# A change to a kernel

A Trainium2 kernel in raw Bass. Each change is traced through the code before it is run; then its result is given, and at the end why.

## The inputs

The reference program's inputs, by name, type and shape:

~~~text
L0_attn_x: float32 [4, 512, 1024]
L0_ffn_W_base: float32 [1024, 1024]
L0_ffn_b_base: float32 [1024]
L0_ffn_W_gate: float32 [8, 1024]
L0_ffn_A: float32 [8, 16, 1024]
L0_ffn_B: float32 [8, 1024, 16]
L1_attn_wq_a: float32 [256, 1024]
L1_attn_q_a_ln_w: float32 [256]
L1_attn_wq_b: float32 [4096, 256]
L1_attn_wkv_a: float32 [128, 1024]
L1_attn_kv_a_ln_w: float32 [64]
L1_attn_wkv_b: float32 [6144, 64]
L1_attn_wo: float32 [1024, 4096]
L1_ffn_W: float32 [1024, 1024]
L1_ffn_b: float32 [1024]
L1_ffn_A: float32 [8, 16, 1024]
L1_ffn_B: float32 [8, 1024, 16]
L1_ffn_router_W: float32 [8, 1024]
L1_ffn_router_b: float32 [8]
~~~

## The kernel

This version passes the check below. Parts that the changes do not touch are left out, as marked.

~~~python
import math
from contextlib import ExitStack
import numpy as np
import concourse.bass as bass
from concourse import mybir
F = mybir.dt.float32
R = mybir.dt.float32r
H16 = mybir.dt.float16
BF = mybir.dt.bfloat16
U32 = mybir.dt.uint32
ALU = mybir.AluOpType
ACT = mybir.ActivationFunctionType
AX = mybir.AxisListType
NT = 16
D = 1024
KD = 8
# ... lines 17 to 21 left out
C_ID, C_COS, C_SIN, C_MEAN, C_MASK, C_SEL, C_IOTA, C_N = 0, 128, 384, 640, 1152, 1280, 1288, 1296
# ... lines 23 to 25 left out
class Queue:
    def __init__(self, sem):
        self.sem, self.ops, self.key = sem, [], 0
    def put(self, fn, toks, tok=None):
# ... lines 30 to 33 left out
    def do(self, fn, *toks):
        return self.put(fn, toks, Token(self.sem))
    def run(self, fn, *toks):
        self.put(fn, toks)
    def dma(self, out, in_, slot, *toks):
        slot.n += 16
        self.put(lambda e, s=slot.sem: e.dma_start(out, in_).then_inc(s, 16), toks)
        return Token(slot.sem, slot.n)
# ... lines 42 to 44 left out
        for _, _, _, tok in self.ops:
# ... lines 46 to 48 left out
    def issue(self, e):
        seen = {}
        def wait(toks):
            for tok in toks:
                if isinstance(tok, (list, tuple)):
                    wait(tok)
                elif tok is not None and seen.get(id(tok.sem), 0) < tok.val:
                    seen[id(tok.sem)] = tok.val
                    e.wait_ge(tok.sem, tok.val)
        for _, toks, fn, tok in self.ops:
# ... lines 59 to 68 left out
class Phase:
    def __init__(self, nc, name):
        self.nc, self.name, self.ctx, self.k = nc, name, ExitStack(), 0
        self.pe, self.act, self.dve, self.pool, self.sp = [
            Queue(self.ctx.enter_context(nc.semaphore(f"{name}_{e}"))) for e in ("pe", "act", "dve", "pool", "sp")]
    def sb(self, name, shape, dt=F):
        return self.ctx.enter_context(self.nc.sbuf_tensor(f"{self.name}_{name}", shape, dt))
    def bank(self, name, dt=F):
        n = 512 if dt == F else 1024
        return self.ctx.enter_context(self.nc.psum_tensor(f"{self.name}_{name}", [128, n], dt))
    def slot(self):
        self.k += 1
        return Slot(self.ctx.enter_context(self.nc.semaphore(f"{self.name}_s{self.k}")))
# ... lines 82 to 91 left out
class Ring:
    def __init__(self, bufs):
        self.bufs, self.i, self.free = bufs, -1, [[] for _ in bufs]
    def next(self):
        self.i = (self.i + 1) % len(self.bufs)
        return self.i, self.bufs[self.i], self.free[self.i]
# ... lines 98 to 100 left out
def mm3(q, out, a, b, start, stop, *toks, sig=False, **kw):
    mm(q, out, a[0], b[0], start, False, *toks, **kw)
    mm(q, out, a[0], b[1], False, False, **kw)
    return mm(q, out, a[1], b[0], False, stop, sig=sig, **kw)
def f(ap):
    return ap.bitcast(F)
class Norm:
    def __init__(self, ph, n, half):
        self.ph, self.half = ph, half
        self.st = Ring([ph.sb(f"st{i}", [128, 2, 6]) for i in range(n)])
        self.mv = Ring([ph.sb(f"mv{i}", [128, 4]) for i in range(n)])
    def stats(self, x, *toks):
        ph = self.ph
        _, st, _ = self.st.next()
        i, mv, free = self.mv.next()
# ... lines 116 to 118 left out
        t = ph.pool.do(lambda e: e.tensor_scalar(mv[:, 2:3], mv[:, 1:2], 1e-5, None, ALU.add), t)
        t = ph.pool.do(lambda e: e.tensor_tensor(mv[:, 3:4], mv[:, 2:3], self.half, ALU.pow), t)
# ... lines 121 to 126 left out
        self.mv.free[i] = [t]
        return t
    def apply(self, h, x, s, *toks):
        i, mv, t = s
        t = self.ph.dve.do(lambda e: e.tensor_scalar(h, x, mv[:, 0:1], mv[:, 3:4], ALU.subtract, ALU.mult), t, *toks)
        self.mv.free[i] = [t]
        return t
def layers(nc, a, out):
    root = ExitStack()
    with root:
        def sb(name, shape, dt=F):
# ... lines 138 to 144 stand in the diff
        maskb = sb("maskb", [128, 128], BF)
        half = sb("half", [128, 1])
        ident = cst[:, C_ID:C_ID + 128]
        xb = sb("xb", [128, NT, D])
        g = dict(nc=nc, a=a, out=out, wbd=wbd, mwd=mwd, otd=otd, cst=cst, vec=vec, identb=identb, maskb=maskb,
                 half=half[:, 0:1], ident=ident, xb=xb)
        first(**g)
        lora_layer(0, **g)
        with ExitStack() as mid:
            def m(name, shape, dt=F):
# ... lines 155 to 160 stand in the diff
        out_projection(**g)
        lora_layer(1, **g)
def first(nc, a, wbd, mwd, cst, vec, identb, maskb, half, ident, xb, **_):
    ph = Phase(nc, "A")
    pe, act, dve, pool, sp = ph.pe, ph.act, ph.dve, ph.pool, ph.sp
    s_c = ph.slot()
    sp.dma(cst[:, :], a["cst"], s_c)
    t_cst = sp.dma(vec[:, :], a["vec"], s_c)
    t_half = pool.do(lambda e: e.memset(half, -0.5))
    act.do(lambda e: e.activation(identb[:, :], ident, ACT.Copy), t_cst)
    act.do(lambda e: e.activation(maskb[:, :], cst[:, C_MASK:C_MASK + 128], ACT.Copy))
    hT = ph.sb("hT", [128, KD, 2048])
    xs = [ph.slot() for _ in range(4)]
    hb = Ring([ph.sb(f"h{i}", [128, D]) for i in range(2)])
    tr = Ring([ph.bank(f"tr{i}") for i in range(2)])
    ob = Ring([ph.bank(f"ob{i}") for i in range(2)])
    mb_ = [ph.bank(f"m{i}") for i in range(2)]
    wb_ = [ph.bank(f"w{i}") for i in range(2)]
    norm = Norm(ph, 3, half)
    t_x = []
    for i in range(4):
        t_x.append(sp.dma(xb[:, 4 * i:4 * i + 4, :], a["x"][512 * i:512 * i + 512, :].rearrange("(t p) d -> p t d", p=128), xs[i]))
# ... lines 183 to 185 left out
    s_g, s_v = ph.slot(), ph.slot()
    t_wv = sp.dma(wv[:, :, :], a["wv"], s_v)
# ... lines 188 to 192 left out
    free = dict(wqn=[], mb=[[], []], wb=[[], []])
# ... lines 194 to 198 left out
    def load_wo(kt):
        i, w, fr = wo.next()
        loaded[kt] = (i, w, sp.dma(w[:, :, :], a["wo"][256 * kt:256 * kt + 256, :].rearrange("(h j) d -> j h d", j=128), s_wo[i], fr))
    def absorbed(G):
        t_in = loaded["g"]
        done = []
# ... lines 205 to 210 left out
        for k in range(2):
            n, o, fr = bst.next()
# ... lines 213 to 219 left out
        for hf in range(2):
# ... lines 221 to 227 left out
        wo.free[i] = [t]
# ... lines 229 to 236 left out
    def apply(t):
        i, h, fr = hb.next()
# ... lines 239 to 242 left out
    for t in range(NT):
# ... lines 244 to 248 left out
        for q in range(2):
            b, ps, fb = tr.next()
            for k in range(4):
                tt = mm(pe, ps[:, 128 * k:128 * k + 128], h[:, 128 * (4 * q + k):128 * (4 * q + k) + 128], ident, True, True,
                        ta, fb, t_cst, sig=(k == 3), is_transpose=True)
            dst = hT[:, 4 * q:4 * q + 4, 128 * t:128 * t + 128]
# ... lines 255 to 258 left out
        hb.free[i] = [tt]
# ... lines 260 to 266 left out
    junk.free = [[hb.free[0]]]
# ... lines 268 to 270 left out
    acr.free = [[], [hb.free[1]]]
    SC = 1.0 / (512.0 ** 0.5)
    xv = xb[:, :, :].rearrange("p (n c) d -> p n c d", n=4)
    def scores(j, n, m, toks):
# ... lines 275 to 278 left out
        else:
            i, jk, fr = junk.next()
# ... lines 281 to 319 left out
        b, ps, fb = ob.next()
# ... lines 321 to 326 left out
        dst = xv[:, :, c, 128 * j:128 * j + 128]
        src = ps[:, :].rearrange("p (n c) -> p n c", n=4)
        ob.free[b] = [dve.do(lambda e, d=dst, s=src: e.tensor_tensor(d, s, d, ALU.add), t)]
# ... lines 330 to 336 left out
        toks = []
# ... lines 338 to 344 left out
    kt = 3
    for j in range(KD):
        toks = []
# ... lines 348 to 361 left out
    sp.wait([s.all() for s in s_bst + s_mst])
    ph.end()
def lora_layer(L, nc, a, out, cst, vec, half, ident, xb, **_):
    ph = Phase(nc, f"F{L}")
    pe, act, dve, pool, sp = ph.pe, ph.act, ph.dve, ph.pool, ph.sp
    WT = [ph.sb("wh", [128, KD, W0N], R), ph.sb("wl", [128, KD, W0N], R)]
    BT = [ph.sb("bh", [128, D], R), ph.sb("bl", [128, D], R)]
    bias = ph.sb("bias", [128, D])
    raw = Ring([ph.sb(f"raw{i}", [128, 4, 392]) for i in range(2)])
# ... lines 371 to 374 left out
    landed, t_w = [], {}
    def load_part(n):
        c, q = parts[n]
        i, r, fr = raw.next()
        if c < 3:
            c0, w = CH[c]
            td = sp.dma(r[:, :, 0:w], w_v[:, 4 * q:4 * q + 4, c0:c0 + w], s_raw[i], fr)
        else:
            td = sp.dma(r[:, 0:4, 0:256], a[f"B{L}"].rearrange("p (q n) -> p q n", q=4), s_raw[i], fr)
        landed.append((i, r, td))
    def split_part(n):
        c, q = parts[n]
        i, r, td = landed[n]
        if c < 3:
            c0, w = CH[c]
            src = r[:, :, 0:w]
            hi, lo = [x[:, 4 * q:4 * q + 4, c0:c0 + w] for x in WT]
        else:
            src = r[:, 0:4, 0:256]
            hi, lo = [x[:, :].rearrange("p (q n) -> p q n", q=4) for x in BT]
        t1 = act.do(lambda e: e.activation(hi, src, ACT.Copy), td)
        t2 = dve.do(lambda e: e.tensor_tensor(lo, src, f(hi), ALU.subtract), t1)
        raw.free[i] = [t2]
        t_w[c, q] = [t1, t2]
        if n + 2 < len(parts):
            load_part(n + 2)
# ... lines 401 to 404 left out
    hT = Ring([(ph.sb(f"hTh{i}", [128, KD, 128], R), ph.sb(f"hTl{i}", [128, KD, 128], R)) for i in range(2)])
    tr = Ring([ph.bank(f"tr{i}") for i in range(2)])
    ob = Ring([[ph.bank(f"o{i}{c}") for c in range(3)] for i in range(2)])
# ... lines 408 to 413 left out
    st, ht, res = {}, {}, {}
# ... lines 415 to 417 left out
    def s1(t):
        i, h, fr = hb.next()
        ta = norm.apply(h[:, :], xb[:, t, :], st[t], fr)
        tb = pool.do(lambda e: e.tensor_tensor(xb[:, t, :], xb[:, t, :], bias[:, :], ALU.add), ta, t_bias)
        hs[t] = (i, h, ta, tb)
    def s2(t):
        i, h, ta, tb = hs[t]
        n, (hi, lo), fh = hT.next()
        done = []
        for q in range(2):
            b, ps, fb = tr.next()
            for k in range(4):
                tt = mm(pe, ps[:, 128 * k:128 * k + 128], h[:, 128 * (4 * q + k):128 * (4 * q + k) + 128], ident, True, True,
                        ta, fb, sig=(k == 3), is_transpose=True)
            src = ps[:, :].rearrange("p (k c) -> p k c", k=4)
            t1 = act.do(lambda e, q=q, s=src: e.activation(hi[:, 4 * q:4 * q + 4, :], s, ACT.Copy), tt, fh)
            t2 = dve.do(lambda e, q=q, s=src: e.tensor_tensor(lo[:, 4 * q:4 * q + 4, :], s, f(hi[:, 4 * q:4 * q + 4, :]), ALU.subtract), t1, fh)
            tr.free[b] = [t2]
            done.append([t1, t2])
        hb.free[i] = [tt]
        ht[t] = (n, hi, lo, done, tb)
    def turn(src, scale, tok, fr_scale=()):
        n, (hi, lo), fh = hwT.next()
        b, ps, fb = tr.next()
        tt = mm(pe, ps[:, 0:128], src, ident, True, True, tok, fb, sig=True, is_transpose=True)
        t1 = act.do(lambda e: e.activation(hi[:, :], ps[:, 0:128], ACT.Copy), tt, fh)
        t2 = dve.do(lambda e: e.tensor_tensor(lo[:, :], ps[:, 0:128], f(hi[:, :]), ALU.subtract), t1, fh)
        tr.free[b] = [t2]
        return n, hi, lo, [t1, t2], tt
    def chunk(t, banks, c, fo):
        n, hi, lo, done, _ = ht[t]
        c0, w = CH[c]
        for k in range(KD):
            tk = mm3(pe, banks[c][:, 0:w], (hi[:, k, :], lo[:, k, :]), (WT[0][:, k, c0:c0 + w], WT[1][:, k, c0:c0 + w]),
                     k == 0, k == KD - 1, done[k // 4], t_w[c, k // 4], fo, sig=(k == KD - 1))
        return tk
    def gate(t, banks, tk):
        si, s, fs = sm.next()
        _, ix, _ = mi.next()
        t_ = dve.do(lambda e: e.tensor_copy(s[:, 0:8], banks[0][:, 0:8]), tk, fs)
        t_ = dve.do(lambda e: e.max(s[:, 8:16], s[:, 0:8]), t_)
        tx = dve.do(lambda e: e.max_index(ix[:, :], s[:, 8:16], s[:, 0:8]), t_)
        t_ = dve.do(lambda e: e.tensor_tensor(s[:, 16:17], s[:, 9:10], s[:, 8:9], ALU.subtract), t_)
        te = act.do(lambda e: e.activation(s[:, 17:18], s[:, 16:17], ACT.Exp), t_)
        tf = dve.do(lambda e: e.tensor_copy(s[:, 18:20], ix[:, 0:2]), tx)
        t_ = dve.do(lambda e: e.tensor_scalar(s[:, 20:21], s[:, 17:18], 1.0, None, ALU.add), te)
        t_ = dve.do(lambda e: e.reciprocal(s[:, 21:22], s[:, 20:21]), t_)
        t2 = dve.do(lambda e: e.tensor_tensor(s[:, 22:23], s[:, 17:18], s[:, 21:22], ALU.mult), t_)
        io = cst[:, C_IOTA:C_IOTA + 8]
        t3 = dve.do(lambda e: e.tensor_scalar(s[:, 24:32], io, s[:, 18:19], s[:, 21:22], ALU.is_equal, ALU.mult), tf, t_)
        t4 = dve.do(lambda e: e.tensor_scalar(s[:, 32:40], io, s[:, 19:20], s[:, 22:23], ALU.is_equal, ALU.mult), t2)
        t5 = dve.do(lambda e: e.tensor_tensor(s[:, 40:48], s[:, 24:32], s[:, 32:40], ALU.add), t3, t4)
        wi, w, fw = hw.next()
        rb = s[:, 40:48].unsqueeze(2).to_broadcast([128, 8, 16])
        t6 = dve.do(lambda e: e.tensor_tensor(w[:, :].rearrange("p (e r) -> p e r", e=8),
                                              banks[0][:, 8:136].rearrange("p (e r) -> p e r", e=8), rb, ALU.mult), t5, fw)
        sm.free[si] = [t6]
        return wi, w, t6
    def finish(t, o, banks, toks, extra):
        last = []
        for c, (b0, w) in enumerate([(136, 256), (0, 384), (0, 384)]):
            x0 = [0, 256, 640][c]
            dst = xb[:, t, x0:x0 + w]
            last.append(dve.do(lambda e, c=c, b0=b0, w=w, d=dst: e.tensor_tensor(d, banks[c][:, b0:b0 + w], d, ALU.add), toks[c], extra))
        return last
    def adapt(t, o, banks, g, tw, tb):
        wi, w, t6 = g
        n, hi, lo, tt, tfree = tw
        hw.free[wi] = [tfree]
        toks = []
        for c, (b0, wd) in enumerate([(136, 256), (0, 384), (0, 384)]):
            x0 = [0, 256, 640][c]
            toks.append(mm3(pe, banks[c][:, b0:b0 + wd], (hi[:, :], lo[:, :]), (BT[0][:, x0:x0 + wd], BT[1][:, x0:x0 + wd]),
                            False, True, tt, t_w[3, 0], t6, sig=True, skip_group_check=True))
        hwT.free[n] = [toks[2]]
        ob.free[o] = finish(t, o, banks, toks, tb)
    def begin():
        for t in range(3):
            s0(t)
# ... lines 497 to 532 stand in the diff
    lg = ph.sb("lg", [128, 4, 8])
# ... lines 534 to 560 stand in the diff
        for i in range(4):
            tk = mm(pe, ps[:, 0:8], cst[:, C_MEAN + 128 * i:C_MEAN + 128 * i + 128], lg[:, i, :], i == 0, i == 3,
                    res[4 * b + i][0], fb, sig=(i == 3))
        free["lg"] = [tk]
        t_ = dve.do(lambda e: e.tensor_tensor(rt[:, 0:8], ps[:, 0:8], vec[:, 8:16], ALU.add), tk, free["rt"])
        tr.free[bi] = [t_]
        t_ = dve.do(lambda e: e.tensor_reduce(rt[:, 8:9], rt[:, 0:8], AX.X, ALU.max, negate=True), t_)
        t_ = act.do(lambda e: e.activation(rt[:, 16:24], rt[:, 0:8], ACT.Exp, bias=rt[:, 8:9], accum_out=rt[:, 9:10]), t_)
        t1 = dve.do(lambda e: e.reciprocal(rt[:, 10:11], rt[:, 9:10]), t_)
        t2 = dve.do(lambda e: e.tensor_tensor_reduce(rt[:, 24:32], rt[:, 16:24], cst[:, C_SEL:C_SEL + 8], 1.0, 0.0,
                                                     ALU.mult, ALU.add, rt[:, 11:12]), t_)
        t_r = dve.do(lambda e: e.tensor_scalar(rt[:, 12:13], rt[:, 11:12], rt[:, 10:11], 2.0, ALU.mult, ALU.mult), t1, t2)
        lastr = []
        for i in range(4):
            t = 4 * b + i
            n, (hi, lo), fh = hwT.next()
            k, ps, fb = tr.next()
            tt = mm(pe, ps[:, 0:128], ta_[:, i, :], ident, True, True, res[t][1], fb, sig=True, is_transpose=True)
            t1 = act.do(lambda e, hi=hi, ps=ps: e.activation(hi[:, :], ps[:, 0:128], ACT.Copy, scale=rt[:, 12:13]), tt, fh, t_r)
            t2 = dve.do(lambda e, hi=hi, lo=lo, ps=ps: e.scalar_tensor_tensor(lo[:, :], ps[:, 0:128], rt[:, 12:13], f(hi[:, :]),
                                                                              ALU.mult, ALU.subtract), t1, fh)
            tr.free[k] = [t2]
            for c in range(2):
                k, ps, fb = tr.next()
                tk = mm3(pe, ps[:, :], (hi[:, :], lo[:, :]), (BT[0][:, 512 * c:512 * c + 512], BT[1][:, 512 * c:512 * c + 512]),
                         True, True, t1, t2, fb, t_w[3, 0], sig=True)
                dst = xb[:, t, 512 * c:512 * c + 512]
                td = dve.do(lambda e, d=dst, ps=ps: e.tensor_tensor(d, ps[:, :], d, ALU.add), tk, res[t][2])
                tr.free[k] = [td]
            hwT.free[n] = [tk]
            free["ta"] = [tt]
# ... lines 592 to 604 stand in the diff
    WT = [ph.sb("wh", [128, KD, WN], R), ph.sb("wl", [128, KD, WN], R)]
    raw = ph.sb("raw", [128, KD, WN])
    s_w = [ph.slot() for _ in range(4)]
    t_w = []
    def split_part(n):
        k = 2 * n
        td = sp.dma(raw[:, k:k + 2, :], a["wa"].rearrange("(k p) n -> p k n", p=128)[:, k:k + 2, :], s_w[n])
        t1 = act.do(lambda e: e.activation(WT[0][:, k:k + 2, :], raw[:, k:k + 2, :], ACT.Copy), td)
        t2 = dve.do(lambda e: e.tensor_tensor(WT[1][:, k:k + 2, :], raw[:, k:k + 2, :], f(WT[0][:, k:k + 2, :]), ALU.subtract), t1)
        t_w.extend([[t1, t2]] * 2)
    hb = Ring([ph.sb(f"h{i}", [128, D]) for i in range(2)])
    hT = Ring([(ph.sb(f"hTh{i}", [128, KD, 128], R), ph.sb(f"hTl{i}", [128, KD, 128], R)) for i in range(2)])
    tr = Ring([ph.bank(f"tr{i}") for i in range(3)])
    ob = Ring([ph.bank(f"o{i}") for i in range(2)])
    t3 = Ring([ph.bank(f"t3{i}") for i in range(2)])
    norm = Norm(ph, 3, half)
    ss = Ring([ph.sb(f"ss{i}", [128, 8]) for i in range(2)])
# ... lines 622 to 624 left out
    st, ht, res = {}, {}, {}
    def s0(t):
        st[t] = norm.stats(xb[:, t, :])
    hs = {}
    def s1(t):
        i, h, fr = hb.next()
        hs[t] = (i, h, norm.apply_act(h[:, :], xb[:, t, :], st[t], fr))
    def s1t(t):
        i, h, ta = hs[t]
        n, (hi, lo), fh = hT.next()
        done = []
        for q in range(2):
            b, ps, fb = tr.next()
            for k in range(4):
                tt = mm(pe, ps[:, 128 * k:128 * k + 128], h[:, 128 * (4 * q + k):128 * (4 * q + k) + 128], ident, True, True,
                        ta, fb, sig=(k == 3), is_transpose=True)
            src = ps[:, :].rearrange("p (k c) -> p k c", k=4)
# ... lines 642 to 658 stand in the diff
        si, s, fs = ss.next()
        t1 = act.do(lambda e: e.activation(junk[:, 0:256], ps[:, 0:256], ACT.Square, accum_out=s[:, 0:1]), tk, fs, prev["j"])
        t2 = act.do(lambda e: e.activation(junk[:, 0:64], ps[:, 256:320], ACT.Square, accum_out=s[:, 1:2]), t1)
        prev["j"] = t2
        sq = t2
        t1 = pool.do(lambda e: e.tensor_scalar(s[:, 2:3], s[:, 0:1], 1.0 / 256, 1e-6, ALU.mult, ALU.add), t1)
        t2 = pool.do(lambda e: e.tensor_scalar(s[:, 3:4], s[:, 1:2], 1.0 / 64, 1e-6, ALU.mult, ALU.add), t2)
        t3_ = pool.do(lambda e: e.tensor_tensor(s[:, 4:6], s[:, 2:4], half.to_broadcast([128, 2]), ALU.pow), t1, t2)
        i, q, fq = qk.next()
        mi, m, _ = tm.next()
        b4 = t % 4
        cos, sin = cst[:, C_COS + 64 * b4:C_COS + 64 * b4 + 64], cst[:, C_SIN + 64 * b4:C_SIN + 64 * b4 + 64]
# ... lines 671 to 673 left out
        r4 = dve.do(lambda e: e.tensor_tensor(q[:, 320:384], q[:, 320:384], m[:, :], ALU.add), r1, r2, r3)
        n1 = dve.do(lambda e: e.tensor_scalar(q[:, 0:256], ps[:, 0:256], s[:, 4:5], None, ALU.mult), t3_, fq)
        n2 = dve.do(lambda e: e.tensor_scalar(q[:, 256:320], ps[:, 256:320], s[:, 5:6], None, ALU.mult))
        ob.free[o] = [n2, prev["j"]]
        ss.free[si] = [n2]
        v1 = act.do(lambda e: e.activation(v[0][:, t, :], q[:, 256:320], ACT.Copy), n2)
        v2 = dve.do(lambda e: e.tensor_tensor(v[1][:, t, :], q[:, 256:320], v[0][:, t, :], ALU.subtract), v1)
        posts[t] = (i, q, v2, [n1, n2, r4])
    posts = {}
    def s4(t):
        i, q, v2, ready = posts[t]
        b, p3, fb = t3.next()
        for c in range(3):
            tt = mm(pe, p3[:, 128 * c:128 * c + 128], q[:, 128 * c:128 * c + 128], ident, True, True, ready, fb,
                    sig=(c == 2), is_transpose=True)
        qk.free[i] = [tt, v2]
        parts = []
        for c in range(3):
            hi, lo = [(qT[j][:, c, 128 * t:128 * t + 128] if c < 2 else kT[j][:, 128 * t:128 * t + 128]) for j in range(2)]
            parts.append((hi, lo, vec[:, [0, 1, 3][c]:[0, 1, 3][c] + 1], p3[:, 128 * c:128 * c + 128]))
        for hi, lo, w, src in parts:
            t1 = act.do(lambda e, hi=hi, w=w, src=src: e.activation(hi, src, ACT.Copy, scale=w), tt)
        for hi, lo, w, src in parts:
            t2 = dve.do(lambda e, hi=hi, lo=lo, w=w, src=src: e.scalar_tensor_tensor(lo, src, w, f(hi), ALU.mult, ALU.subtract), t1)
        t3.free[b] = [t2]
    s0(0)
    s0(1)
    s1(0)
    for n in range(4):
        split_part(n)
        if n == 1:
# ... lines 705 to 733 stand in the diff
    QT = Ring([(ph.sb(f"QTh{i}", [128, 512], R), ph.sb(f"QTl{i}", [128, 512], R)) for i in range(2)])
    P = Ring([ph.sb(f"P{i}", [128, 4, 512]) for i in range(2)])
# ... lines 736 to 742 stand in the diff
    PTb = Ring([ph.bank(f"PT{i}") for i in range(BANKS[2])])
    Ob = Ring([ph.bank(f"O{i}") for i in range(BANKS[3])]) if BANKS[3] else qb
    POFF = [0, 512, 896, 1152]
    units = [(g, b, h) for g in range(8) for b in range(4) for h in range(4)]
    wt, qd, st = {}, {}, {}
    raws = {"free": []}
    def load_w(g):
        sp.dma(wraw[:, :, 0:256], wbd[g, :, :, :], s_wb, raws["free"])
        raws[g] = sp.dma(wraw[:, :, 256:512], a["wpe"][g], s_wb)
    def split_w(g, k):
        if k == 0:
            i, w, fr = wb.next()
            wt[g] = (i, w, [], fr)
        i, w, tw, fr = wt[g]
        t1 = pool.do(lambda e: e.tensor_copy(w[0][:, k, :], wraw[:, k, :]), raws[g], fr)
        tw.append(pool.do(lambda e: e.tensor_tensor(w[1][:, k, :], wraw[:, k, :], f(w[0][:, k, :]), ALU.subtract), t1))
# ... lines 759 to 767 stand in the diff
            if (b, tt) in ((2, 0), (2, 2)):
                split_w(g + 1, tt // 2)
        wi, w, tw, _ = wt[g]
        if tt == 0:
            i, q, fq = qs.next()
            qd[g, b] = [i, q, fq, []]
        i, q, fq, toks = qd[g, b]
        bi, ps, fb = qb.next()
        tok = 128 * (4 * b + tt)
        for k in range(2):
            tk = mm3(pe, ps[:, :], (qT[0][:, k, tok:tok + 128], qT[1][:, k, tok:tok + 128]), (w[0][:, k, :], w[1][:, k, :]),
                     k == 0, k == 1, tw, fb, sig=(k == 1))
        if (b, tt) == (3, 3):
            wb.free[wi] = [tk]
# ... lines 782 to 784 left out
        _, m, _ = t2b.next()
# ... lines 786 to 788 left out
        cos, sin = cst[:, C_COS + 64 * tt:C_COS + 64 * tt + 64], cst[:, C_SIN + 64 * tt:C_SIN + 64 * tt + 64]
        t0 = act.do(lambda e: e.activation(qv[:, :, 0:64], pn, ACT.Copy, scale=QSCALE), tk, fq)
        t1 = dve.do(lambda e: e.tensor_tensor(qv[:, :, 64:128], pp, bc(cos, 64), ALU.mult), t0, fq)
        t2 = dve.do(lambda e: e.tensor_tensor(m[:, :, 0:32], pp[:, :, 32:64], bc(sin[:, 0:32], 32), ALU.mult), tk, fm)
        t3 = dve.do(lambda e: e.tensor_tensor(m[:, :, 32:64], pp[:, :, 0:32], bc(sin[:, 32:64], 32), ALU.mult), tk)
        t4 = pool.do(lambda e: e.tensor_tensor(qv[:, :, 64:128], qv[:, :, 64:128], m[:, :, :], ALU.add), t1, t2, t3)
        t2b.free[mi] = [t4]
        qb.free[bi] = [t0, t3]
        toks += [t0, t4]
    def turn_q(u):
        g, b, h = units[u]
        i, q, _, toks = qd[g, b]
        n, (hi, lo), fh = QT.next()
        bi, ps, fb = qb.next()
# ... lines 803 to 806 left out
        t1 = act.do(lambda e: e.activation(hi[:, :], ps[:, :], ACT.Copy), tk, fh)
        t2 = dve.do(lambda e: e.tensor_tensor(lo[:, :], ps[:, :], f(hi[:, :]), ALU.subtract), t1, fh)
        qb.free[bi] = [t2]
        st[u] = dict(QT=(n, hi, lo, [t1, t2]), P=None, exp={})
    def score(u, i):
# ... lines 812 to 816 left out
        n, hi, lo, tq = s["QT"]
        vi, w, fv = s["sv"]
        pi, p, fp = s["P"]
        bi, ps, fb = Sb.next()
        N = 128 * (i + 1)
        M = max(N, 256)
        k0 = 512 * b
# ... lines 824 to 827 left out
        tk = mm(pe, ps[:, 0:M], ql, kT[0][:, k0:k0 + M], False, True, sig=True)
        if i == 0:
            QT.free[n] = [tk]
        t1 = dve.do(lambda e: e.tensor_reduce(w[:, i:i + 1], ps[:, 0:N], AX.X, ALU.max, negate=True), tk, fv)
        t2 = act.do(lambda e: e.activation(p[:, i, 0:N], ps[:, 0:N], ACT.Exp, bias=w[:, i:i + 1], accum_out=w[:, 4 + i:5 + i]), t1, fp)
        Sb.free[bi] = [t2]
        s["exp"][i] = t2
    def turn_p(u, part):
# ... lines 836 to 839 left out
        n, (hi, lo), fh = s["PT"]
        pi, p, _ = s["P"]
        bi, ps, fb = PTb.next()
# ... lines 843 to 848 left out
        dst = [(0, 512), (512, 512), (1024, 256)][part]
        t1 = act.do(lambda e: e.activation(hi[:, dst[0]:dst[0] + dst[1]], ps[:, 0:dst[1]], ACT.Copy), tk, fh)
        t2 = dve.do(lambda e: e.tensor_tensor(lo[:, dst[0]:dst[0] + dst[1]], ps[:, 0:dst[1]], hi[:, dst[0]:dst[0] + dst[1]], ALU.subtract), t1, fh)
        PTb.free[bi] = [t2]
# ... lines 853 to 856 left out
    def values(u):
        g, b, h = units[u]
        s = st[u]
        n, (hi, lo), _ = s["PT"]
        bi, ps, fb = Ob.next()
        for i in range(4):
            for j in range(i + 1):
                c = AT[j] + 128 * (i - j)
                t = 4 * b + j
                mm(pe, ps[:, 64 * i:64 * i + 64], hi[:, c:c + 128], v[0][:, t, :], j == 0, False, s["pt"], fb)
                mm(pe, ps[:, 64 * i:64 * i + 64], hi[:, c:c + 128], v[1][:, t, :], False, False)
                tk = mm(pe, ps[:, 64 * i:64 * i + 64], lo[:, c:c + 128], v[0][:, t, :], False, j == i, sig=(i == 3 and j == 3))
        PT.free[n] = [tk]
        vi, w, _ = s["sv"]
        t1 = dve.do(lambda e: e.reciprocal(w[:, 8:12], w[:, 4:8]), [s["exp"][i] for i in range(4)])
# ... lines 872 to 874 left out
        oi, o, fo = st["os"]
        hp = 64 * (u % 2)
        rb = w[:, 8:12].unsqueeze(2).to_broadcast([128, 4, 64])
        t2 = dve.do(lambda e: e.tensor_tensor(o[:, :, hp:hp + 64], ps[:, 0:256].rearrange("p (i r) -> p i r", i=4), rb, ALU.mult), tk, t1, fo)
        Ob.free[bi] = [t2]
        sv.free[vi] = [t2]
        st["ost"].append(t2)
    def turn_o(u):
        g, b, h = units[u]
        kt = (4 * g + h) // 2
        oi, o, _ = st["os"]
        bi, ps, fb = qb.next()
# ... lines 887 to 899 stand in the diff
            "q": lambda u: query(*units[u][:2], u % 4), "tq": turn_q, "v": values, "to": lambda u: turn_o(u) if u % 2 else None}
    lags = [lag for _, lag in STAGES]
    for u in range(-max(lags), NU - min(lags)):
        for n, (name, lag) in enumerate(STAGES):
            if not 0 <= u + lag < NU:
                continue
            pe.key = pool.key = sp.key = u
            act.key = u + ORDER_ACT.index(name) / 32 if name in ORDER_ACT else u
            dve.key = u + ORDER_DVE.index(name) / 32
            todo[name](u + lag)
    for q in (pe, act, dve, pool, sp):
        q.key = NU + 99
    sp.wait([s.all() for s in s_ot])
    ph.end()
def out_projection(nc, a, mwd, otd, xb, **_):
    ph = Phase(nc, "E")
# ... lines 916 to 973 stand in the diff
    c[:, C_ID:C_ID + 128] = np.eye(128)
    dim, base, factor = 64, 10000.0, 128.0
    def corr_dim(r):
        return dim * math.log(2048 / (r * 2 * math.pi)) / (2 * math.log(base))
    low, high = max(math.floor(corr_dim(32.0)), 0), min(math.ceil(corr_dim(1.0)), dim - 1)
    hi = high + 0.001 if low == high else float(high)
    ramp = np.clip((np.arange(dim // 2, dtype=np.float32) - low) / (hi - low), 0.0, 1.0)
    keep = 1.0 - ramp
# ... lines 982 to 991 left out
    c[:, C_MEAN:C_MEAN + 512] = np.repeat(w.T[:, :, None], 128, 2).reshape(128, 512)
# ... lines 993 to 996 left out
def layout(i):
# ... lines 998 to 1001 left out
    for L, (G, A, W, B, b) in enumerate([("L0_ffn_W_gate", "L0_ffn_A", "L0_ffn_W_base", "L0_ffn_B", "L0_ffn_b_base"),
                                         ("L1_ffn_router_W", "L1_ffn_A", "L1_ffn_W", "L1_ffn_B", "L1_ffn_b")]):
# ... lines 1004 to 1015 left out
    vec = np.ones((128, 16), np.float32)
# ... lines 1017 to 1033 left out
~~~

## The check

Each version is built for the chip and then run in the instruction-level simulator with its race detector on. The run must end, and the outputs must be finite and agree with the reference within bounds. A version can fail by a data race, a semaphore race, a deadlock, NaN or inf, wrong values, a read of memory that it has not written, or a refusal by the build. The simulator fills memory that was never written with NaN and refuses most reads of bytes that still belong to an earlier tile.

## Change 1, to the kernel above

~~~diff
--- before.py
+++ after.py
@@ -138,7 +138,7 @@
             return root.enter_context(nc.sbuf_tensor(name, shape, dt))
         wbd = nc.dram_tensor("wbd", [8, 128, 2, 256], F, kind="Internal").ap()
         mwd = nc.dram_tensor("mwd", [2, 128, 16, 512], F, kind="Internal").ap()
-        otd = nc.dram_tensor("otd", [2, NT, 128, 16, 128], F, kind="Internal").ap()
+        otd = nc.dram_tensor("otd", [NT, 128, 16, 128], F, kind="Internal").ap()
         cst = sb("cst", [128, C_N])
         vec = sb("vec", [128, 16])
         identb = sb("identb", [128, 128], BF)
@@ -155,6 +155,7 @@
                 return mid.enter_context(nc.sbuf_tensor(name, shape, dt))
             g["qT"] = [m("qTh", [128, 2, 2048], R), m("qTl", [128, 2, 2048], R)]
             g["kT"] = [m("kTh", [128, 2048], R), m("kTl", [128, 2048], R)]
+            g["wb0"], g["wraw"] = (m("wb0h", [128, 2, 512], R), m("wb0l", [128, 2, 512], R)), m("wraw", [128, 2, 512])
             g["v"] = [m("vh", [128, NT, 64], H16), m("vl", [128, NT, 64], H16)]
             projections(**g)
             attention(**g)
@@ -497,36 +498,51 @@
         s1(0)
         s2(0)
         split_part(0)
+        s1(1)
         split_part(1)
-        s1(1)
+        s2(1)
     def ahead(t):
         if t + 3 < NT:
             s0(t + 3)
         if t + 2 < NT:
             s1(t + 2)
+    def columns(t, banks, c, fo):
+        tk = chunk(t, banks, c, fo)
+        if t == 0 and c < 2:
+            split_part(2 * c + 2)
+            split_part(2 * c + 3)
+        if t == 0 and c == 2:
+            split_part(6)
+        return tk
     begin()
     if L == 0:
-        for t in range(NT):
-            o, banks, fo = ob.next()
-            n, _, _, _, tb = ht[t]
+        T = [dict() for _ in range(NT)]
+        def col0(t):
+            T[t]["o"] = ob.next()
+            o, banks, fo = T[t]["o"]
             ahead(t)
-            tk = chunk(t, banks, 0, fo)
-            g = gate(t, banks, tk)
+            T[t]["g"] = gate(t, banks, columns(t, banks, 0, fo))
+        def col1(t):
+            o, banks, fo = T[t]["o"]
+            columns(t, banks, 1, fo)
+            T[t]["w"] = turn(T[t]["g"][1][:, :], None, T[t]["g"][2])
+        def col2(t):
+            o, banks, fo = T[t]["o"]
+            hT.free[ht[t][0]] = [columns(t, banks, 2, fo)]
+            adapt(t, o, banks, T[t]["g"], T[t]["w"], ht[t][4])
+        for t in range(2):
+            col0(t)
+        for t in range(2):
+            col1(t)
+        col2(0)
+        s2(2)
+        col2(1)
+        for t in range(2, NT):
+            col0(t)
             if t + 1 < NT:
                 s2(t + 1)
-            if t == 0:
-                split_part(2)
-                split_part(3)
-            chunk(t, banks, 1, fo)
-            if t == 0:
-                split_part(4)
-                split_part(5)
-            tw = turn(g[1][:, :], None, g[2])
-            tk = chunk(t, banks, 2, fo)
-            hT.free[n] = [tk]
-            if t == 0:
-                split_part(6)
-            adapt(t, o, banks, g, tw, tb)
+            col1(t)
+            col2(t)
         ph.end()
         return
     ta_ = ph.sb("ta", [128, 4, 128])
@@ -534,27 +550,23 @@
     rt = ph.sb("rt", [128, 40])
     s_out = ph.slot()
     free = dict(ta=[], lg=[], rt=[])
-    def s2_routed(t):
-        o, banks, fo = ob.next()
-        n, _, _, _, tb = ht[t]
+    T = [dict() for _ in range(NT)]
+    def col0(t):
+        T[t]["o"] = ob.next()
+        o, banks, fo = T[t]["o"]
         ahead(t)
-        toks = [chunk(t, banks, 0, fo)]
+        T[t]["k"] = [columns(t, banks, 0, fo)]
         i = t % 4
-        t1 = act.do(lambda e: e.activation(lg[:, i, :], banks[0][:, 0:8], ACT.Copy), toks[0], free["lg"])
+        t1 = act.do(lambda e: e.activation(lg[:, i, :], banks[0][:, 0:8], ACT.Copy), T[t]["k"][0], free["lg"])
         t2 = act.do(lambda e: e.activation(ta_[:, i, :], banks[0][:, 8:136], ACT.Copy), free["ta"])
-        if t + 1 < NT:
-            s2(t + 1)
-        for c in (1, 2):
-            if t == 0:
-                split_part(2 * c)
-                split_part(2 * c + 1)
-            toks.append(chunk(t, banks, c, fo))
-        if t == 0:
-            split_part(6)
-        hT.free[n] = [toks[2]]
-        last = finish(t, o, banks, toks, [tb, t2])
-        ob.free[o] = last
-        return t1, t2, last
+        T[t]["c"] = [t1, t2]
+    def col(t, c):
+        o, banks, fo = T[t]["o"]
+        T[t]["k"].append(columns(t, banks, c, fo))
+        if c == 2:
+            hT.free[ht[t][0]] = [T[t]["k"][2]]
+            last = ob.free[o] = finish(t, o, banks, T[t]["k"], [ht[t][4], T[t]["c"][1]])
+            res[t] = (*T[t]["c"], last)
     def s3_routed(b):
         _, ps, fb = tr.next()
         bi = tr.i
@@ -592,13 +604,24 @@
             lastr = [t1, t2]
             sp.dma(out[128 * t:128 * t + 128, :], xb[:, t, :], s_out, td)
         free["rt"] = lastr
-    for t in range(NT):
-        res[t] = s2_routed(t)
+    col0(0)
+    col0(1)
+    col(0, 1)
+    col(1, 1)
+    col(0, 2)
+    s2(2)
+    col(1, 2)
+    for t in range(2, NT):
+        col0(t)
+        if t + 1 < NT:
+            s2(t + 1)
+        col(t, 1)
+        col(t, 2)
         if t % 4 == 3:
             s3_routed(t // 4)
     sp.wait(s_out.all())
     ph.end()
-def projections(nc, a, cst, vec, half, ident, xb, qT, kT, v, **_):
+def projections(nc, a, wbd, cst, vec, half, ident, xb, qT, kT, v, wb0, wraw, **_):
     ph = Phase(nc, "C")
     pe, act, dve, pool, sp = ph.pe, ph.act, ph.dve, ph.pool, ph.sp
     WN = 384
@@ -642,17 +665,20 @@
             t1 = act.do(lambda e, q=q, s=src: e.activation(hi[:, 4 * q:4 * q + 4, :], s, ACT.Copy), tt, fh)
             t2 = dve.do(lambda e, q=q, s=src: e.tensor_tensor(lo[:, 4 * q:4 * q + 4, :], s, f(hi[:, 4 * q:4 * q + 4, :]), ALU.subtract), t1, fh)
             tr.free[b] = [t2]
-            done += [t1, t2]
+            done.append([t1, t2])
         hb.free[i] = [tt]
         ht[t] = (n, hi, lo, done)
-    def s2(t):
-        o, ps, fo = ob.next()
+    def s2(t, q):
+        if q == 0:
+            res[t] = ob.next()
+        o, ps, fo = res[t]
         n, hi, lo, done = ht[t]
-        for k in range(KD):
+        for k in range(4 * q, 4 * q + 4):
             tk = mm3(pe, ps[:, 0:WN], (hi[:, k, :], lo[:, k, :]), (WT[0][:, k, :], WT[1][:, k, :]), k == 0, k == KD - 1,
-                     done, t_w[k], fo, sig=(k == KD - 1))
-        hT.free[n] = [tk]
-        res[t] = (o, ps, tk)
+                     done[q], t_w[k], fo, sig=(k == KD - 1))
+        if q == 1:
+            hT.free[n] = [tk]
+            res[t] = (o, ps, tk)
     prev = {"j": None}
     def s3(t):
         o, ps, tk = res[t]
@@ -705,29 +731,37 @@
             s1t(0)
             s1(1)
             s0(2)
+    s_wb = ph.slot()
+    sp.dma(wraw[:, :, 0:256], wbd[0, :, :, :], s_wb)
+    t_wb = sp.dma(wraw[:, :, 256:512], a["wpe"][0], s_wb)
     for t in range(NT + 2):
+        if t < NT:
+            s2(t, 0)
+        if t + 1 < NT:
+            s1t(t + 1)
+        if 1 <= t <= NT:
+            s3(t - 1)
+        if t < NT:
+            s2(t, 1)
+        if t >= 2:
+            s4(t - 2)
         if t + 3 < NT:
             s0(t + 3)
-        if t < NT:
-            s2(t)
         if t + 2 < NT:
             s1(t + 2)
-        if 1 <= t <= NT:
-            s3(t - 1)
-        if t + 1 < NT:
-            s1t(t + 1)
-        if t >= 2:
-            s4(t - 2)
+        if t in (10, 11):
+            k = t - 10
+            t1 = pool.do(lambda e, k=k: e.tensor_copy(wb0[0][:, k, :], wraw[:, k, :]), t_wb)
+            pool.do(lambda e, k=k: e.tensor_tensor(wb0[1][:, k, :], wraw[:, k, :], f(wb0[0][:, k, :]), ALU.subtract), t1)
     ph.end()
 STAGES = [("s3", 0), ("pa", -1), ("s2", 0), ("pb", -1), ("s1", 0), ("pc", -1), ("s0", 0), ("q", 6), ("tq", 2), ("v", -2), ("to", -2)]
 BANKS = (2, 3, 2, 1)
 ORDER_ACT = ["s3", "s2", "pa", "s1", "pb", "s0", "pc", "q", "tq", "to"]
 ORDER_DVE = ["s3", "s2", "pa", "s1", "pb", "s0", "pc", "q", "tq", "v", "to"]
-def attention(nc, a, wbd, otd, cst, vec, identb, maskb, ident, qT, kT, v, n_units=128, **_):
+def attention(nc, a, wbd, otd, cst, vec, identb, maskb, ident, qT, kT, v, wb0, wraw, n_units=128, **_):
     ph = Phase(nc, "D")
     pe, act, dve, pool, sp = ph.pe, ph.act, ph.dve, ph.pool, ph.sp
-    wb = Ring([(ph.sb(f"wbh{i}", [128, 2, 512], R), ph.sb(f"wbl{i}", [128, 2, 512], R)) for i in range(2)])
-    wraw = ph.sb("wraw", [128, 2, 512])
+    wb = Ring([wb0, (ph.sb("wbh", [128, 2, 512], R), ph.sb("wbl", [128, 2, 512], R))])
     s_wb = ph.slot()
     qs = Ring([ph.sb(f"qs{i}", [128, 4, 4, 128]) for i in range(2)])
     t2b = Ring([ph.sb(f"t2{i}", [128, 4, 64]) for i in range(2)])
@@ -736,7 +770,7 @@
     PT = Ring([(ph.sb(f"PTh{i}", [128, 1280], H16), ph.sb(f"PTl{i}", [128, 1280], H16)) for i in range(2)])
     sv = Ring([ph.sb(f"sv{i}", [128, 16]) for i in range(4)])
     os = Ring([ph.sb(f"os{i}", [128, 4, 128]) for i in range(2)])
-    OT = Ring([(ph.sb(f"OTh{i}", [128, 512], R), ph.sb(f"OTl{i}", [128, 512], R)) for i in range(2)])
+    OT = Ring([ph.sb(f"OT{i}", [128, 512]) for i in range(2)])
     s_ot = [ph.slot() for _ in range(2)]
     qb = Ring([ph.bank(f"q{i}") for i in range(BANKS[0])])
     Sb = Ring([ph.bank(f"S{i}") for i in range(BANKS[1])])
@@ -759,9 +793,7 @@
         raws["free"] = [tw[-1]]
     def query(g, b, tt):
         if (g, b, tt) == (0, 0, 0):
-            load_w(0)
-            split_w(0, 0)
-            split_w(0, 1)
+            wt[0] = (wb.next()[0], wb0, [], None)
         if g + 1 < (n_units + 15) // 16:
             if (b, tt) == (0, 1):
                 load_w(g + 1)
@@ -887,13 +919,11 @@
         for i in range(4):
             tk = mm(pe, ps[:, 128 * i:128 * i + 128], o[:, i, :], ident, True, True, st["ost"], fb, sig=(i == 3), is_transpose=True)
         os.free[oi] = [tk]
-        n, (hi, lo), fh = OT.next()
-        t1 = act.do(lambda e: e.activation(hi[:, :], ps[:, :], ACT.Copy), tk, fh)
-        t2 = dve.do(lambda e: e.tensor_tensor(lo[:, :], ps[:, :], f(hi[:, :]), ALU.subtract), t1, fh)
-        qb.free[bi] = [t2]
-        for hl, x in enumerate((hi, lo)):
-            t = sp.dma(otd[hl, 4 * b:4 * b + 4, :, kt, :].rearrange("t p c -> p t c"), f(x[:, :]).rearrange("p (t c) -> p t c", t=4), s_ot[n], t1, t2)
-        OT.free[n] = [t]
+        n, x, fh = OT.next()
+        t1 = act.do(lambda e: e.activation(x[:, :], ps[:, :], ACT.Copy), tk, fh)
+        qb.free[bi] = [t1]
+        OT.free[n] = [sp.dma(otd[4 * b:4 * b + 4, :, kt, :].rearrange("t p c -> p t c"), x[:, :].rearrange("p (t c) -> p t c", t=4),
+                             s_ot[n], t1)]
     NU = n_units
     todo = {"s3": lambda u: score(u, 3), "s2": lambda u: score(u, 2), "s1": lambda u: score(u, 1), "s0": lambda u: score(u, 0),
             "pa": lambda u: turn_p(u, 0), "pb": lambda u: turn_p(u, 1), "pc": lambda u: turn_p(u, 2),
@@ -916,58 +946,118 @@
     pe, act, dve, pool, sp = ph.pe, ph.act, ph.dve, ph.pool, ph.sp
     M = [ph.sb("mh", [128, 16, 512], R), ph.sb("ml", [128, 16, 512], R)]
     OT = Ring([(ph.sb(f"oh{i}", [128, 16, 128], R), ph.sb(f"ol{i}", [128, 16, 128], R)) for i in range(3)])
-    s_o = [ph.slot() for _ in range(3)]
-    ob = Ring([ph.bank(f"o{i}") for i in range(4)])
-    raw = Ring([ph.sb(f"raw{i}", [128, 2, 512]) for i in range(2)])
-    s_m = [ph.slot() for _ in range(2)]
-    work = [(hf, t) for hf in range(2) for t in range(NT)]
-    ot, free_m, t_m, lots = {}, {}, {}, []
-    def load(n):
-        hf, t = work[n]
-        i, o, fr = OT.next()
-        for hl in range(2):
-            tk = sp.dma(f(o[hl][:, :, :]), otd[hl, t, :, :, :], s_o[i], fr)
-        ot[n] = (i, o, tk)
+    rawo = Ring([ph.sb(f"ro{i}", [128, 8, 128]) for i in range(3)])
+    rawm = Ring([ph.sb(f"rm{i}", [128, 2, 512]) for i in range(2)])
+    s_o, s_m = [ph.slot() for _ in range(3)], [ph.slot() for _ in range(2)]
+    ob = Ring([ph.bank(f"o{i}") for i in range(6)])
+    t_m, free_m, lots, cols = {}, {}, [], []
+    def split(hi, lo, r, td, fr):
+        t1 = act.do(lambda e: e.activation(hi, r, ACT.Copy), td, fr)
+        return [t1, dve.do(lambda e: e.tensor_tensor(lo, r, f(hi), ALU.subtract), t1)]
     def load_m(hf, c):
-        i, r, fr = raw.next()
-        lots.append((hf, c, i, r, sp.dma(r[:, :, :], mwd[hf, :, 2 * c:2 * c + 2, :], s_m[i], fr)))
+        i, r, fr = rawm.next()
+        lots.append((c, i, r, sp.dma(r[:, :, :], mwd[hf, :, 2 * c:2 * c + 2, :], s_m[i], fr)))
     def split_m():
-        hf, c, i, r, td = lots.pop(0)
-        hi, lo = [x[:, 2 * c:2 * c + 2, :] for x in M]
-        t1 = act.do(lambda e: e.activation(hi, r[:, :, :], ACT.Copy), td, free_m.get(c))
-        t2 = dve.do(lambda e: e.tensor_tensor(lo, r[:, :, :], f(hi), ALU.subtract), t1)
-        raw.free[i] = [t2]
-        t_m[c] = [t1, t2]
+        c, i, r, td = lots.pop(0)
+        t_m[c] = split(M[0][:, 2 * c:2 * c + 2, :], M[1][:, 2 * c:2 * c + 2, :], r[:, :, :], td, free_m.get(c))
+        rawm.free[i] = t_m[c]
+    def take():
+        i, o, _ = OT.next()
+        return dict(i=i, o=o, t={})
+    def load_o(s, t, k0, n):
+        i, r, fr = rawo.next()
+        cols.append((s, k0, n, i, r, sp.dma(r[:, 0:n, :], otd[t, :, k0:k0 + n, :], s_o[i], fr)))
+    def split_o():
+        s, k0, n, i, r, td = cols.pop(0)
+        tk = split(s["o"][0][:, k0:k0 + n, :], s["o"][1][:, k0:k0 + n, :], r[:, 0:n, :], td, OT.free[s["i"]])
+        rawo.free[i] = tk
+        for k in range(k0, k0 + n):
+            s["t"][k] = tk
+    def product(s, bank, kts, mark=False):
+        i, ps, fb = bank
+        for kt in kts:
+            tk = mm3(pe, ps[:, :], (s["o"][0][:, kt, :], s["o"][1][:, kt, :]), (M[0][:, kt, :], M[1][:, kt, :]), kt == 0, kt == 15,
+                     s["t"][kt], t_m[kt // 2], fb, sig=True)
+        if mark:
+            free_m[kts[-1] // 2] = [tk]
+        return tk
+    def add(hf, t, s, bank, tk):
+        i, ps, _ = bank
+        OT.free[s["i"]] = [tk]
+        dst = xb[:, t, 512 * hf:512 * hf + 512]
+        ob.free[i] = [dve.do(lambda e: e.tensor_tensor(dst, ps[:, :], dst, ALU.add), tk)]
+    G = 3
+    ss, banks = [take() for _ in range(G)], [ob.next() for _ in range(G)]
     load_m(0, 0)
-    load(0)
+    for t in range(G):
+        load_o(ss[t], t, 0, 2)
     load_m(0, 1)
     for c in range(8):
         split_m()
+        for t in range(G):
+            split_o()
+            if c + 1 < 8:
+                load_o(ss[t], t, 2 * c + 2, 2)
         if c + 2 < 8:
             load_m(0, c + 2)
-        if c == 3:
-            load(1)
-    for n, (hf, t) in enumerate(work):
-        if n + 2 < len(work):
-            load(n + 2)
-        if n == NT - 1:
+        for t in range(G):
+            tk = product(ss[t], banks[t], (2 * c, 2 * c + 1))
+            if c == 7:
+                add(0, t, ss[t], banks[t], tk)
+    work = [(0, t) for t in range(G, NT)] + [(1, t) for t in range(NT)]
+    ot = {}
+    def halves(n):
+        return [(n, 0), (n, 8)]
+    queue = [x for n in range(len(work)) for x in halves(n)]
+    pos = {"load": 0, "split": 0}
+    def load_next():
+        if pos["load"] < len(queue):
+            n, k0 = queue[pos["load"]]
+            pos["load"] += 1
+            if k0 == 0:
+                ot[n] = take()
+            load_o(ot[n], work[n][1], k0, 8)
+    def split_next():
+        if pos["split"] < len(queue):
+            pos["split"] += 1
+            split_o()
+    for _ in range(3):
+        load_next()
+    split_next()
+    load_next()
+    split_next()
+    load_next()
+    n = 0
+    while n < len(work):
+        hf, t = work[n]
+        if (hf, t) == (0, NT - 2):
             load_m(1, 0)
             load_m(1, 1)
-        i, o, to = ot[n]
-        bi, ps, fb = ob.next()
-        for kt in range(16):
-            tk = mm3(pe, ps[:, :], (o[0][:, kt, :], o[1][:, kt, :]), (M[0][:, kt, :], M[1][:, kt, :]), kt == 0, kt == 15,
-                     to, t_m[kt // 2], fb, sig=(kt % 2 == 1))
-            if kt % 2 == 1 and n == NT - 1:
-                free_m[kt // 2] = [tk]
-        if n == NT - 1:
+            banks = [ob.next(), ob.next()]
+            while pos["split"] < 2 * (n + 2):
+                split_next()
+                load_next()
             for c in range(8):
+                for i in range(2):
+                    tk = product(ot[n + i], banks[i], (2 * c, 2 * c + 1), i == 1)
+                    if c == 7:
+                        add(hf, t + i, ot[n + i], banks[i], tk)
                 split_m()
                 if c + 2 < 8:
                     load_m(1, c + 2)
-        OT.free[i] = [tk]
-        dst = xb[:, t, 512 * hf:512 * hf + 512]
-        ob.free[bi] = [dve.do(lambda e, d=dst, ps=ps: e.tensor_tensor(d, ps[:, :], d, ALU.add), tk)]
+            for _ in range(2):
+                split_next()
+                load_next()
+            n += 2
+            continue
+        bank = ob.next()
+        for k0 in (0, 8):
+            tk = product(ot[n], bank, range(k0, k0 + 8))
+            while pos["split"] < min(len(queue), 2 * (n + 1) + 2 * (k0 // 8) + 1):
+                split_next()
+                load_next()
+        add(hf, t, ot[n], bank, tk)
+        n += 1
     ph.end()
 def shape_constants():
     c = np.zeros((128, C_N), np.float32)
~~~

### Trace

1. Hunks in order.
 - `otd` loses its leading 2.
 - `mid` gains `wb0` (two [128,2,512] R) and `wraw`.
 - `lora_layer`: `begin` adds `s2(1)`; `columns` carries the splits; both layers run tiles 0 and 1 column by column.
 - `projections`: `s2(t, q)` in halves, `done` per half, new slot `s_wb`, pool split of `wraw` at t = 10, 11.
 - `attention`: `wb` ring starts with `wb0`, group 0 load removed, `OT` is one fp32 tile, one DMA per `turn_o`.
 - `out_projection`: raw `otd` is split on chip; rings `rawo` 3, `rawm` 2, `OT` 3, 6 banks.

2. Space per partition. Root: 65536+5184+64+256+256+4 = 71300. `mid`: 32768+16384+8192+4096+4096 = 65536, giving 136836. Phase C adds 24576+12288+8192+16384 = 61440, so 198276 plus small rings; the qk and tm ring sizes are left out, and three q tiles would add 4608. The limit is about 212992. Phase D visible: 136836+8192+16384+2048+8192+16384+10240+256+4096+4096 = 206724, against 210820 before. Phase E: 71300+65536+49152+12288+8192 = 206468. Banks: C 7, D 8, E 6, F 8. All fit.

3. Is every `next()` in `lora_layer` called after the previous user's free token is recorded? `hT` has two buffers: `s2(0)` takes 0, `s2(1)` takes 1, `s2(2)` takes 0. In L 0, `col2(0)` records `hT.free` before `s2(2)`; in L 1, `col(0, 2)` does. `s2(3)` takes 1 inside t = 2, after tile 1's column 2. The last, `s2(15)`, is called in t = 14 after column 2 of tile 13. Closed.

4. `ob`: `col0(0)` takes 0, `col0(1)` takes 1, `col0(2)` takes 0 after `adapt(0)` or `finish` of tile 0 sets `ob.free`. If hb has two buffers, `ahead(1)` issues `s1(3)` on hb 1, whose free was set by `s2(1)` in `begin`; `ahead(2)` issues `s1(4)` after `s2(2)`. For the statistics, `s0(t + 3)` still follows `s1(t)`. No gap there.

5. Are weight tokens present at lookup? `chunk` reads `t_w[c, k // 4]` while tracing. Parts 0, 1 are split in `begin`; 2, 3 after chunk 0 of tile 0; 4, 5 after chunk 1; 6 after chunk 2, before `adapt(0)` reads `t_w[3, 0]`. Each key exists, and split order 0..6 keeps the `raw` ring as it was.

6. In L 0, `gate(1)` now precedes `turn(0)`, and `turn(1)` precedes `adapt(0)`. Hence `hw` and `hwT` hold two live entries. With two buffers the third use follows `adapt(0)`, which sets both frees. Their declarations fall in left-out lines 408 to 413, so their length cannot be confirmed; a length of one would race. Nothing printed shows that.

7. PSUM accumulation in L 0: tile 0's banks still hold sums that `adapt` adds to while tile 1's are written. The Trainium skill (PSUM) says a first matmul clears bits only in its own bank and quadrants. Each tile has three separate banks, so `adapt` with start False adds onto tile 0's sums. `gate` reads bank 0 before `adapt` writes it, through `t6`. L 1's `finish` still waits `T[t]["c"][1]`, so ACT's read precedes DVE's.

8. L 1 `res`: at t = 3, `s3_routed(0)` needs `res[0..3]`; `col(t, 2)` sets each. `col0(4)` writes `lg`/`ta_` slot 0 after `free` was updated. In order.

9. `projections`: in trip t, `s2(t,0)` opens bank t%2, freed by `s3(t-2)` in trip t-1. `s1t(t+1)` takes hT (t+1)%2, freed by `s2(t-1,1)`. `s1(t+2)` uses hb t%2, freed by `s1t(t)`. Transposes between halves go to `tr` banks. `res[t]` is the ring tuple until q == 1; `s3(t-1)` reads only the finished one. `s4(t-2)` finds `posts` from trip t-1. The last trip, t = 17, runs only `s4(15)`. Sound.

10. Who writes `wb0`? DMAs of `wbd[0]` and `wpe[0]` raise `s_wb` to 32, `t_wb`. Phase A waited its staging slots before ending. Pool waits 32, writes hi, waits `t1`, writes lo, for k = 0 and 1; both operands are in SBUF. Phase D starts after `ph.end()`, so `tw` may be empty. Group 1 takes ring slot 1; group 2 takes slot 0 with group 0's (3,3) token. `load_w(1)` has no free token for `wraw`, whose last pool read was in the ended phase. The body of `end` is left out, but all phase buffers rely on it.

11. `turn_o`: ACT alone reads `ps`, and `qb.free` is `t1`. ACT waits the old DMA token before rewriting x, so each `s_ot` slot has one DMA in flight and 16 per use. `[128,4,128]` matches the destination.

12. Phase E prologue: rawo takes 0, 1, 2; each `split_o` frees the buffer that the following `load_o` takes. `rawm` behaves likewise. DVE's write of lo is behind `fr` through `t1`. Three groups use three banks.

13. Can `split_o` read `OT.free` before the prior occupant's `add`? Before n = 0, split = 2, load = 5. Trip n = 0 raises split to 3, then 5; half 4 is item 2, slot 2, freed by the prologue. Trip n = 1 reaches 7; half 6 is item 3, slot 0, freed by `add` of n = 0. In general half 2n+4 is item n+2, whose slot was item n-1's. Products of n need 2n+2 splits and find 2n+3. Closed.

14. The crossing: (0,14) is n = 11, with split = 25, raised to 26, covering items 11 and 12. Products for c run on both, then `split_m` writes M chunk c behind `free_m[c]`, tile 15's last matmul of c; the Trainium skill (TensorE) says matmuls complete in program order, so tile 14's are done. Then halves 26, 27 go to item 13, slot 1, last held by item 10. n = 13 starts with 28, reaches 31; half 30 is item 15, slot 0, last held by item 12, already added. The end caps at 58 halves for 29 items. The six-bank ring always returns a bank whose `add` is recorded.

15. Every printed wait points at an operation traced earlier on unkeyed queues, so no cycle appears. The riskiest access is `split_o` into a recycled `OT` slot, closed by `OT.free[s["i"]] = [tk]` in `add`. The remaining doubt is the unseen length of `hw` and `hwT`. The forecast is a pass.

Verdict before the run: it passes the check (chance of passing: 85 in 100).

### Result

The version passed the check.

## Why change 1 passed

A near version read memory that it had not written, or went out of bounds:

~~~text
RuntimeError: Attempt to read data for sbuf tensor wb0h (id: 77) accessed memory that's potentially conflicting with
  - F0_wl (line 75, 
~~~

From that version to this one (the hunks that bear on the fault; 8 others are left out):

~~~diff
--- before.py
+++ after.py
@@ -594,11 +605,22 @@
             sp.dma(out[128 * t:128 * t + 128, :], xb[:, t, :], s_out, td)
         free["rt"] = lastr
-    for t in range(NT):
-        res[t] = s2_routed(t)
+    col0(0)
+    col0(1)
+    col(0, 1)
+    col(1, 1)
+    col(0, 2)
+    s2(2)
+    col(1, 2)
+    for t in range(2, NT):
+        col0(t)
+        if t + 1 < NT:
+            s2(t + 1)
+        col(t, 1)
+        col(t, 2)
         if t % 4 == 3:
             s3_routed(t // 4)
     sp.wait(s_out.all())
     ph.end()
-def projections(nc, a, cst, vec, half, ident, xb, qT, kT, v, **_):
+def projections(nc, a, wbd, cst, vec, half, ident, xb, qT, kT, v, wb0, wraw, **_):
     ph = Phase(nc, "C")
     pe, act, dve, pool, sp = ph.pe, ph.act, ph.dve, ph.pool, ph.sp
@@ -707,17 +732,26 @@
             s1(1)
             s0(2)
+    s_wb = ph.slot()
+    sp.dma(wraw[:, :, 0:256], wbd[0, :, :, :], s_wb)
+    t_wb = sp.dma(wraw[:, :, 256:512], a["wpe"][0], s_wb)
     for t in range(NT + 2):
+        if t < NT:
+            s2(t, 0)
+        if t + 1 < NT:
+            s1t(t + 1)
+        if 1 <= t <= NT:
+            s3(t - 1)
+        if t < NT:
+            s2(t, 1)
+        if t >= 2:
+            s4(t - 2)
         if t + 3 < NT:
             s0(t + 3)
-        if t < NT:
-            s2(t)
         if t + 2 < NT:
             s1(t + 2)
-        if 1 <= t <= NT:
-            s3(t - 1)
-        if t + 1 < NT:
-            s1t(t + 1)
-        if t >= 2:
-            s4(t - 2)
+        if t in (10, 11):
+            k = t - 10
+            t1 = pool.do(lambda e, k=k: e.tensor_copy(wb0[0][:, k, :], wraw[:, k, :]), t_wb)
+            pool.do(lambda e, k=k: e.tensor_tensor(wb0[1][:, k, :], wraw[:, k, :], f(wb0[0][:, k, :]), ALU.subtract), t1)
     ph.end()
 STAGES = [("s3", 0), ("pa", -1), ("s2", 0), ("pb", -1), ("s1", 0), ("pc", -1), ("s0", 0), ("q", 6), ("tq", 2), ("v", -2), ("to", -2)]
~~~

The riskiest change is that attention no longer loads its first group. `wt[0] = (wb.next()[0], wb0, [], None)` hands `wb0` to the matmuls with an empty token list, so its bytes must be written before the phase starts. `projections` does that. Two DMAs fill `wraw`, and `t_wb` stands at 32. Pool then copies into `wb0[0]` and subtracts into `wb0[1]`, for k = 0 at t = 10 and k = 1 at t = 11, before `ph.end()`. The body of `end` is not printed.

The near version very likely already had that attention code: no printed hunk between the versions alters it, though eight hunks are left out, and the message shows a read of `wb0h`. Its `projections` took neither `wbd`, `wb0` nor `wraw`, and had no load and no split. Nothing printed then wrote `wb0` before group 0 used it. The message says a read of `wb0h` met bytes potentially conflicting with `F0_wl`, a weight tensor of the earlier layer phase. The reader is not named; likely it is the first `mm3` in `query`. The rule is the checker's: most reads of bytes that still belong to an earlier tile are refused. On a chip those matmuls would use stale bytes (not run).

The trace in hindsight. Step 10 decided it: it asked who writes `wb0` and found both writers before phase D. Step 15 ranked `split_o` as riskiest, while the near run broke at `wb0`.

Step 13 is false in "Products of n need 2n+2 splits and find 2n+3". The first product of n = 0 finds 2, and the first of n = 13 finds 28, each 2n+2. That is still enough, so the conclusion stands.

Step 15 is false in "on unkeyed queues" as a statement about every printed wait. `attention` sets `pe.key`, `act.key`, `dve.key`, `pool.key` and `sp.key`, and ACT and DVE get keys from `ORDER_ACT` and `ORDER_DVE`, so the order of tracing alone does not exclude a cycle there. The pass shows none.

Step 6 left the lengths of `hw` and `hwT` open (left-out lines), and step 4 assumed two `hb` buffers. The pass shows no fault there in the simulator, without printing the lengths. Step 10 also rested on the left-out body of `end`.

To carry over. When a buffer's first fill is moved into an earlier phase and its reader is given an empty token list, find the lines in that earlier phase that write every part of it before the phase ends.
